# A change to a kernel

A Trainium2 kernel in raw Bass. Each change is traced through the code before it is run; then its result is given, and at the end why.

## The inputs

From the reference program:

~~~python
kernel_name = 'mk_hybrid_d1_jaxref_r8_90fca9'
~~~

The reference program's inputs, by name, type and shape:

~~~text
L0_attn_a_x: float32 [4, 1024, 128]
L0_attn_a_omega_proj_w: float32 [2016, 128]
L0_attn_a_omega_proj_b: float32 [2016]
L0_attn_a_omega_out_w: float32 [128, 64]
L0_attn_a_omega_out_b: float32 [128]
L0_attn_a_vq_proj_in_w: float32 [64, 128]
L0_attn_a_vq_proj_in_b: float32 [64]
L0_attn_a_vq_proj_out_w: float32 [128, 64]
L0_attn_a_vq_proj_out_b: float32 [128]
L0_attn_a_codebook: float32 [32, 64]
L0_attn_a_omega_mix: float32 []
L0_attn_a_vq_mix: float32 []
L0_attn_a_norm_w: float32 [128]
L0_attn_b_Wq: float32 [16, 8, 128]
L0_attn_b_bq: float32 [16, 8]
L0_attn_b_Wk: float32 [16, 8, 128]
L0_attn_b_bk: float32 [16, 8]
L0_attn_b_Wv: float32 [16, 8, 128]
L0_attn_b_bv: float32 [16, 8]
L0_attn_b_Wo: float32 [128, 128]
L0_attn_b_bo: float32 [128]
L0_ffn_router_w: float32 [8, 128]
L0_ffn_w1: float32 [8, 128, 256]
L0_ffn_w2: float32 [8, 256, 128]
~~~

## The kernel

This version passes the check below. Parts that the changes do not touch are left out, as marked.

~~~python
from contextlib import ExitStack
import concourse.bass as bass
from concourse import mybir
ALU = mybir.AluOpType
ACT = mybir.ActivationFunctionType
AX = mybir.AxisListType
F32 = mybir.dt.float32
F32R = mybir.dt.float32r
I32 = mybir.dt.int32
U32 = mybir.dt.uint32
P = 128
B, L, D = 4, 1024, 128
TPB = L // P
BLK = 512
NBLK = B * L // BLK
TPK = BLK // P
LNA = 4
RMA = 2
OD = 64
VD, VC = 64, 32
E, HID = 8, 256
CH = HID // P
H, DH = 16, 8
HG = 4
NG = H // HG
RB = 32
STEPS = 2 * TPB
BSTEPS = NG * STEPS
LN_EPS, RMS_EPS, NORM_EPS = 1e-5, 1e-6, 1e-12
RSQRT_MAGIC = 1597463007.0
OMEGA_HALF = OD * OD // 2
C_ID, C_NMQ, C_NMK, C_IOTA, C_ONE, C_END = 0, 128, 129, 130, 162, 163
def ds(start, n):
    return bass.ds(start, n)
class Chain:
    def __init__(self, eng, sem):
        self.eng, self.sem, self.n, self.base = eng, sem, 0, 0
    def __call__(self, ins):
        self.n += 1
        ins.then_inc(self.sem, 1)
        self.eng.wait_ge(self.sem, self.base + self.n)
    def enter(self, rounds_done, per_round):
        self.base, self.n0 = rounds_done * per_round, self.n
    def leave(self, rounds, per_round):
        assert self.n - self.n0 == per_round, (self.n - self.n0, per_round)
        self.base, self.n = 0, self.n0 + rounds * per_round
FFN_CHAIN = 23
ATT_CHAIN = 44
def hybrid_layer(nc, a, out):
    ctx = ExitStack()
    with ctx:
        def sb(name, shape, dt=F32):
            return ctx.enter_context(nc.sbuf_tensor(name, shape, dt))
        def ps(name, shape, dt=F32):
            return ctx.enter_context(nc.psum_tensor(name, shape, dt))
        def sem(name):
            return ctx.enter_context(nc.semaphore(name))
# ... lines 58 to 62 left out
        w2s = sb("w2s", [P, E * CH, D])
        Km = sb("Km", [P, NG, HG, L], F32R)
        Q = sb("Q", [P, NG, L], F32R)
        PB = sb("PB", [P, 2, HG, BLK])
        SC = sb("SC", [P, 4096])
        VH = sb("VH", [P, 2048])
        Vg = sb("Vg", [P, 2, TPB, HG, RB])
        Kst = sb("Kst", [P, BLK], F32R)
        tr = sb("tr", [P, BLK], F32R)
# ... lines 72 to 91 left out
        one = cst[:, C_ONE:C_END].rearrange("p (a b c) -> p a b c", a=1, b=1)
        relu_b, sq_b = PB[:, 0], PB[:, 1]
        hTa = PB[:].rearrange("p a j n -> p (a j n)")
        w_om = SC[:]
        ob = SC[:, 0:1024].rearrange("p (t c) -> p t c", c=P)
        oT2 = SC[:, 1024:2048]
        MX = SC[:, 2048:2560].rearrange("p (t c) -> p t c", c=P)
# ... lines 99 to 103 left out
        hbA = w2f.rearrange("p (r t d) -> p r t d", r=LNA, d=D)
        par_buf = (VH[:], w2f)
        Vst = VH[:, 0:1024]
        hf = VH[:, 1024:2048].rearrange("p (u n) -> p u n", u=2)
        w1f = VH[:]
        wqf = Vg[:].rearrange("p a t j r -> p (a t j r)")[:, 0:2 * NG * P]
        st = sb("st", [P, LNA * TPK, 6])
        mv = sb("mv", [P, LNA * TPK, 2])
        ve = sb("ve", [P, LNA * TPK])
        rs = sb("rs", [P, LNA * TPK])
        nt = sb("nt", [P, LNA * TPK])
        ssq = sb("ssq", [P, NBLK * TPK])
        hsum = sb("hsum", [P, NBLK])
        hm = sb("hm", [P, B])
        lgT = sb("lgT", [E, BLK])
        lg = sb("lg", [P, TPK, E])
        m8 = sb("m8", [P, TPK, 8])
        ix = sb("ix", [P, TPK, 8], U32)
        ixf = sb("ixf", [P, TPK, 2])
        dd = sb("dd", [P, TPK])
        ed = sb("ed", [P, TPK])
        eds = sb("eds", [P, TPK])
        pr = sb("pr", [P, 2, TPK])
        wa = sb("wa", [P, TPK, E])
        wb = sb("wb", [P, TPK, E])
        mxp = sb("mxp", [P, TPB, HG])
        rc = sb("rc", [P, TPK, HG])
        vgf = Vg[:].rearrange("p a t j r -> p (a t j r)")
        Ub = vgf[0:OD, 1024:1280].rearrange("p (b j) -> p b j", b=B)
        Nn = SC[0:OD, 1024:1280].rearrange("p (b j) -> p b j", b=B)
        Wout = vgf[0:OD, 1280:1408]
        Wouth = vgf[0:OD, 1408:1536]
        Mg = SC[:, 1536:2048].rearrange("p (b d) -> p b d", b=B)
        wpi = vgf[:, 1536:1600]
        wpo = vgf[0:VD, 1600:1728]
        code = vgf[0:VC, 1728:1792]
        coden = vgf[0:VC, 1792:1856]
        bpb = vgf[0:B, 1856:1920]
        crow = SC[:, 2048:2560].rearrange("p (b d) -> p b d", b=B)
        row = lgT[0:1, :].rearrange("p (k d) -> p k d", k=4)
        cbrow = vgf[0:1, 1920:2048]
        bpc = sb("bpc", [VD, 1])
        v4 = sb("v4", [B, VD])
        v4n = sb("v4n", [B, VD])
        vT = sb("vT", [VD, B])
        vqT = sb("vqT", [VD, B])
        vnT = sb("vnT", [VD, B])
        cnT = sb("cnT", [VD, VC])
        ssn = sb("ssn", [VC, 2])
        rsn = sb("rsn", [VC, 2])
        ntn = sb("ntn", [VC, 2])
        sc4 = sb("sc4", [B, VC])
        m84 = sb("m84", [B, 8])
        ix4 = sb("ix4", [B, 8], U32)
        if4 = sb("if4", [B, 1])
        oh = sb("oh", [B, VC])
        ohT = sb("ohT", [VC, B])
        pad = sb("pad", [1, 1])
        bvc = sb("bvc", [P, 1])
        mix = small[:, 0:1]
        vqm = small[:, 1:2]
        six = ps("six", [P, 6, BLK])
        big, s1 = six[:, 0:4], six[:, 4:6]
        se = six[:, 0:2]
        sm = six[:, 2:6].rearrange("p (r a) n -> p r (a n)", a=2)
        acc = ps("acc", [P, BLK])
        misc = ps("misc", [P, BLK])
        S = {n: sem(n) for n in (
            "x0_loaded", "x1_loaded", "x2_loaded", "x3_loaded", "cst_loaded", "w1_loaded", "w2_loaded",
            "wom_loaded", "vq_loaded", "attw_loaded", "wqk_loaded", "ub_loaded", "bu0_loaded", "bu1_loaded",
            "dve_step", "h_ready", "lnt_done", "ht_ready", "hlo_ready",
            "w1_split", "rw_split", "wqk_split", "km_zeroed", "pool_zeroed", "fills_done",
            "hm_ready", "vqp_done", "par_done", "par_taken", "ubt_done", "nn_ready", "om_done", "om_taken",
            "cn_ready", "cnt_done", "cnt_taken", "vsc_done", "oh_ready", "oht_done", "oht_taken", "code_done",
            "vq_ready", "crow_done", "crow_ready", "mg_ready", "cb_ready", "cbr_done", "cbr_taken", "cbb_done",
            "cbb_ready", "a2_done", "a2_sq", "t_ready", "x1_ready",
            "router_done", "lgt_stored", "lg_done", "lg_taken", "d_ready", "ed_ready",
            "hid_done", "relu_done", "sqv_done", "sqa_done", "y_done", "comb_done",
            "s2_done", "s1_done", "pv_done", "exp_done", "max_done", "acc_stored",
            "qkp_done", "qkp_taken", "qk_split", "km_stored", "mx_ready", "mxt_done", "q_shifted",
            "ot_done", "o_normed", "obt_done", "obt_stored", "wo_done", "x_added", "x_biased",
            "v_done", "v_stored", "vg_ready", "out_stored", "mx_zeroed")}
        G_ = S.__getitem__
        x_loaded = [G_(f"x{b}_loaded") for b in range(B)]
        block = ctx.enter_context(nc.Block())
        def ln_count(kind, n):
            return NBLK * kind + n + 1
        def bank_a1(n):
            return misc[:] if n % 2 == 0 else acc[:]
        @block.sync
        def _(sp):
            xv = a["x"].rearrange("b (p i) d -> p b (i d)", p=P)
            for b in range(B):
                sp.dma_start(x[:, b * L:(b + 1) * L], xv[:, b, :]).then_inc(x_loaded[b], 16)
                if b == 0:
                    sp.dma_start(cst[:], a["cst"]).then_inc(G_("cst_loaded"), 16)
            sp.dma_start(w1f.rearrange("p (e h) -> p e h", e=E),
                         a["w1"].rearrange("e d h -> d e h")).then_inc(G_("w1_loaded"), 16)
            sp.dma_start(w_om, a["w_om"]).then_inc(G_("wom_loaded"), 16)
            for dst, src in ((Wout, a["woutT"]), (wpi, a["wpiT"]), (wpo, a["wpoT"]), (code, a["cb"]),
                             (row[0:1, 0, :], a["bpo"]), (row[0:1, 1, :], a["bout"]), (row[0:1, 2, :], a["bo"]),
                             (bpc[:], a["bpi"].rearrange("a n -> n a")), (bpb, a["bpi"].broadcast_to([B, VD])),
                             (mix, a["mix"].broadcast_to([P, 1])), (vqm, a["vqm"].broadcast_to([P, 1])),
                             (nwb[:], a["nw"].broadcast_to([P, D])), (bvc[:], a["bv"].rearrange("a n -> n a"))):
                sp.dma_start(dst, src).then_inc(G_("vq_loaded"), 16)
            for dst, src in ((wqf[:, 0:NG * P], a["wqs"]), (wqf[:, NG * P:2 * NG * P], a["wks"]),
                             (rwf[:], a["rwT"])):
                sp.dma_start(dst, src).then_inc(G_("wqk_loaded"), 16)
            for dst, src in ((wvT[:], a["wvT"]), (woT[:], a["woT"]), (bqk[:, 0:NG], a["bqs"]),
                             (bqk[:, NG:2 * NG], a["bks"])):
                sp.dma_start(dst, src).then_inc(G_("attw_loaded"), 16)
            for hv in range(2):
                if hv == 0:
                    sp.wait_ge(G_("w1_split"), 2)
                else:
                    sp.wait_ge(G_("lnt_done"), NBLK)
                sp.dma_start(par_buf[hv][32:32 + B, :], a["b_om"][:, hv * OMEGA_HALF:(hv + 1) * OMEGA_HALF]
                             .broadcast_to([B, OMEGA_HALF])).then_inc(G_(f"bu{hv}_loaded"), 16)
            for hv in range(2):
                sp.wait_ge(G_("par_taken"), 4 * (hv + 1))
                for b in range(B):
                    sp.dma_start(Ub[hv * 32:(hv + 1) * 32, b, :],
                                 par_buf[hv][b:b + 1, :].rearrange("o (i j) -> o i j", j=OD)
                                 ).then_inc(G_("ub_loaded"), 16)
            sp.wait_ge(G_("ub_loaded"), 32 * B)
            sp.dma_start(w2s[:], a["w2"].rearrange("e (c h) d -> h (e c) d", c=CH)).then_inc(G_("w2_loaded"), 16)
            def spread_keys(done, g):
                for half in range(2):
                    sp.wait_ge(G_("qk_split"), 4 * done + 2 * half + 1)
                    for j in range(HG):
                        sp.dma_start(Km[RB * j:RB * (j + 1), g, j, half * BLK:(half + 1) * BLK].bitcast(F32),
                                     Kst[RB * j:RB * (j + 1), :].bitcast(F32)).then_inc(G_("km_stored"), 16)
            sp.wait_ge(G_("km_zeroed"), 1)
# ... lines 237 to 251 left out
        def _(pl):
# ... lines 253 to 262 left out
            for g in range(NG):
                ins = pl.memset(Km[:, g].bitcast(F32), 0.0)
            ins.then_inc(G_("km_zeroed"), 1)
            def residual_add(n):
                pl.wait_ge(G_("t_ready"), n + 1)
                pl.tensor_tensor(x[:, n * BLK:(n + 1) * BLK], x[:, n * BLK:(n + 1) * BLK], tA[:, n % 2, :],
                                 ALU.add).then_inc(G_("x1_ready"), 1)
            def low_part(kind, n):
                m = NBLK * (kind - 1) + n + 1
                pl.wait_ge(G_("ht_ready"), ln_count(kind, n))
                pl.tensor_tensor(hTl[:, ds((n % 4) * BLK, BLK)], hf_block(n), hTh[:, ds((n % 4) * BLK, BLK)]
                                 .bitcast(F32), ALU.subtract).then_inc(G_("hlo_ready"), 1)
                return m
            def hf_block(n):
                return VH[:, ds(1024 + (n % 2) * BLK, BLK)]
# ... lines 278 to 294 left out
            def bias_block(n):
                pl.wait_ge(G_("h_ready"), ln_count(2, n))
                xb = x[:, ds(n * BLK, BLK)].rearrange("p (t c) -> p t c", c=D)
                pl.tensor_tensor(xb, xb, cbb[:].rearrange("p (o c) -> p o c", o=1).broadcast_to([P, TPK, D]),
                                 ALU.add).then_inc(G_("x_biased"), 1)
            def group_values(g):
                v = Vst.rearrange("p (t h d) -> p t h d", t=TPB, d=DH)[:, :, HG * g:HG * (g + 1), :]
                pl.tensor_tensor(Vg[:, g % 2, :, :, 0:DH], v, one.broadcast_to([P, TPB, HG, DH]), ALU.mult).then_inc(G_("vg_ready"), 1)
            low_part(2, 0)
            low_part(2, 1)
# ... lines 305 to 309 left out
            bias_block(1)
            def attention_batch(b, last):
                group_values(1)
                if not last:
                    for u in range(2):
                        low_part(2, 2 * b + 2 + u)
                        bias_block(2 * b + 2 + u)
                for g in (2, 3):
                    pl.wait_ge(G_("pv_done"), BSTEPS * b + STEPS * (g - 1))
                    group_values(g)
                if not last:
                    pl.wait_ge(G_("v_stored"), 2 * b + 4)
                    pl.wait_ge(G_("pv_done"), BSTEPS * b + STEPS * 3)
                    group_values(0)
                if not last:
                    pl.wait_ge(G_("pv_done"), BSTEPS * b + BSTEPS)
            with pl.Fori(0, B - 1) as b:
                attention_batch(b, False)
# ... lines 328 to 332 left out
        def _(act):
            def ht_out(kind, n, guard=None):
                act.wait_ge(G_("lnt_done"), ln_count(kind, n))
                if guard is not None:
                    act.wait_ge(*guard)
                act.activation(VH[:, ds(1024 + (n % 2) * BLK, BLK)], misc[:], ACT.Copy)
                act.activation(hTh[:, ds((n % 4) * BLK, BLK)], misc[:], ACT.Copy).then_inc(G_("ht_ready"), 1)
# ... lines 340 to 354 left out
            def lo_free(kind, n):
                return G_("hlo_ready"), NBLK * (kind - 1) + n - 1
            def experts_block(f, n, last, beside=None):
                N = NBLK * f + n
                act.wait_ge(G_("router_done"), N + 1)
                act.activation(lgT[:], s1[0:E, 0, :], ACT.Copy).then_inc(G_("lgt_stored"), 1)
                for e in range(E):
# ... lines 362 to 364 left out
                        if c == 0 and not (f == 0 and n_is(n, 0) and e < 2):
                            act.wait_ge(G_("sqv_done"), E * N + e - 1)
                        act.activation(relu_b[:, q % 4, :], big[:, q % 2, :], ACT.Relu
                                       ).then_inc(G_("relu_done"), 1)
                    act.wait_ge(G_("relu_done"), CH * E * N + CH * e + 2)
                    if not (f == 0 and n_is(n, 0) and e < 2):
                        act.wait_ge(G_("y_done"), E * N + e - 1)
                    act.activation(sq_b[:, 2 * (e % 2) + 1, :], relu_b[:, (CH * e + 1) % 4, :], ACT.Square
                                   ).then_inc(G_("sqa_done"), 1)
                    if e == 1:
                        act.wait_ge(G_("d_ready"), N + 1)
                        act.activation(ed[:], dd[:], ACT.Exp).then_inc(G_("ed_ready"), 1)
                    if e == 6 and not last:
                        ht_out(2 * f + 1, n + 1, lo_free(2 * f + 1, n + 1))
                    if beside:
                        beside(e)
            def n_is(n, v):
                return isinstance(n, int) and n == v
            def experts(f):
                experts_block(f, 0, False, attention_end if f else None)
                with act.Fori(1, NBLK - 1) as n:
                    experts_block(f, n, False)
                experts_block(f, NBLK - 1, True, None if f else attention_start)
            def attention_start(e):
                if e == 0:
                    act.wait_ge(G_("attw_loaded"), 64)
                    act.activation(bqs, bqk[:, 0:NG], ACT.Copy, scale=DH ** -0.5).then_inc(G_("cb_ready"), 1)
                    act.wait_ge(G_("cb_ready"), 1)
                elif e in (1, 5):
                    ht_out(2, e // 5)
                elif e in (3, 4, 7):
                    proj_out(0, {3: 0, 4: 1, 7: 2}[e], 0)
            def attention_end(e):
                if e in (2, 3):
                    output_rows(B - 1, e - 2)
            def proj_out(count, task, g):
                act.wait_ge(G_("qkp_done"), count + task + 1)
                if not (isinstance(count, int) and count + task < 1):
                    act.wait_ge(G_("qk_split"), count + task)
                bias = bqs[:, g:g + 1] if task % 2 else bqk[:, NG + g:NG + g + 1]
                scale = DH ** -0.5 if task % 2 else 1.0
                act.activation(qf[:, task % 2, :], misc[:], ACT.Identity, bias=bias, scale=scale)
                act.activation(tr[:], misc[:], ACT.Identity, bias=bias, scale=scale
                               ).then_inc(G_("qkp_taken"), 1)
            def v_out(count, r):
                act.wait_ge(G_("v_done"), count + r + 1)
                act.activation(Vst[:, r * BLK:(r + 1) * BLK], misc[:], ACT.Copy).then_inc(G_("v_stored"), 1)
            bqs = small[:, 8:8 + NG]
            experts(0)
            proj_out(0, 3, 0)
            for r in range(2):
                v_out(0, r)
            for t in range(4):
                proj_out(4, t, 1)
            def output_rows(b, r):
                act.wait_ge(G_("obt_done"), 2 * b + r + 1)
                act.activation(oT2[:, r * BLK:(r + 1) * BLK], misc[:], ACT.Copy).then_inc(G_("obt_stored"), 1)
            def attention_batch(b, first, last):
                for k in range(BSTEPS):
                    g, kk = divmod(k, STEPS)
                    for j in range(HG):
                        act.wait_ge(G_("s2_done"), HG * (BSTEPS * b + k) + j + 1)
                        if j == 0 and not (first and k < 2):
                            act.wait_ge(G_("pv_done"), BSTEPS * b + k - 1)
                        act.activation(PB[:, k % 2, j, :], se[:, j % 2, :], ACT.Exp).then_inc(G_("exp_done"), 1)
                    if kk in (0, 8) and k > 0:
                        acc_out(b, k // 8 - 1, first)
                    if k == 0 and not first:
                        acc_out(b - 1, 7)
                    if k in (3, 8) and not first:
                        output_rows(b - 1, k // 8)
                    if kk in (4, 5, 6, 7) and not (last and g >= 2):
                        proj_out(4 * (4 * b + g + 2), kk - 4, (g + 2) % NG)
                    if not last and g == 3 and kk in (9, 10):
                        if kk == 9:
                            act.wait_ge(G_("vg_ready"), 4 * b + 4)
                        v_out(2 * b + 2, kk - 9)
                    if not last and g in (0, 1) and kk == 14:
                        ht_out(2, 2 * b + 2 + g, (G_("hlo_ready"), NBLK + 2 * b + 1 + g))
                    if last and g == 3 and kk == 9:
                        ht_out(3, 0, (G_("v_done"), 2 * B))
            def acc_out(b, i, first=False):
                act.wait_ge(G_("pv_done"), BSTEPS * b + 8 * (i + 1))
                if not (first and i == 0):
                    act.wait_ge(G_("ot_done"), 8 * b + i)
                act.activation(accS, acc[:], ACT.Copy).then_inc(G_("acc_stored"), 1)
            attention_batch(0, True, False)
            with act.Fori(1, B - 1) as b:
                attention_batch(b, False, False)
            attention_batch(B - 1, False, True)
            acc_out(B - 1, 7)
            experts(1)
        @block.vector
        def _(dve):
            link = Chain(dve, G_("dve_step"))
            def rsqrt(v, y, t):
                yi = y.bitcast(I32)
                link(dve.tensor_scalar(yi, v.bitcast(I32), 1, None, ALU.arith_shift_right))
                link(dve.tensor_scalar(yi, yi, -1.0, RSQRT_MAGIC, ALU.mult, ALU.add))
                for _ in range(3):
                    link(dve.tensor_tensor(t, y, y, ALU.mult))
                    link(dve.scalar_tensor_tensor(out=t, in0=t, scalar=-0.5, in1=v, op0=ALU.mult, op1=ALU.mult))
                    link(dve.scalar_tensor_tensor(out=y, in0=t, scalar=1.5, in1=y, op0=ALU.add, op1=ALU.mult))
            def ln_stats(n, tiles=TPK):
                for i in range(tiles):
                    ins = dve.bn_stats(st[:, i, :], x[:, ds(n * BLK + i * D, D)])
                link(ins)
                dve.memset(pad[:], 0.0)
                for i in range(tiles):
                    ins = dve.bn_aggr(mv[:, i, :], st[:, i, :])
                link(ins)
                link(dve.tensor_scalar(ve[:, 0:tiles], mv[:, 0:tiles, 1], LN_EPS, None, ALU.add))
            def ln_rsqrt(tiles=TPK):
                rsqrt(ve[:, 0:tiles], rs[:, 0:tiles], nt[:, 0:tiles])
            def ln_apply(n, dst, k):
                for i in range(TPK):
                    c = k * TPK + i
                    ins = dve.tensor_scalar(dst[:, i, :], x[:, ds(n * BLK + i * D, D)], mv[:, c, 0:1],
                                            rs[:, c:c + 1], ALU.subtract, ALU.mult)
                ins.then_inc(G_("h_ready"), 1)
            def ln_norm(kind, n):
                if not (kind == 1 and n_is(n, 0)):
                    dve.wait_ge(G_("lnt_done"), ln_count(kind, n) - 1)
                ln_apply(n, hb, 0)
            def layer_norm(kind, n):
                ln_stats(n)
                ln_rsqrt()
                ln_norm(kind, n)
            def n_is(n, v):
                return isinstance(n, int) and n == v
            def over_b(ap):
                return ap.broadcast_to([ap.shape[0], B, D])
# ... lines 497 to 522 left out
            def omega_params(c):
                dve.wait_ge(G_(f"bu{c // 4}_loaded"), 16)
                dve.wait_ge(G_("par_done"), c + 1)
                buf, cols = par_buf[c // 4], slice((c % 4) * BLK, (c % 4 + 1) * BLK)
                dve.tensor_tensor(buf[0:B, cols], big[0:B, c % 4, :], buf[32:32 + B, cols], ALU.add
                                  ).then_inc(G_("par_taken"), 1)
# ... lines 529 to 568 left out
            for s in range(3):
# ... lines 570 to 572 left out
                if s == 0:
                    dve.scalar_tensor_tensor(out=y, in0=z, scalar=1.0 / 6.0, in1=over_b(Wouth.rearrange(
                        "p (o d) -> p o d", o=1)), op0=ALU.mult, op1=ALU.add).then_inc(G_("om_taken"), 1)
                elif s == 1:
                    dve.tensor_tensor(y, z, over_b(Wout.rearrange("p (o d) -> p o d", o=1)), ALU.add
                                      ).then_inc(G_("om_taken"), 1)
                else:
                    link(dve.tensor_tensor(y, z, over_b(Wout.rearrange("p (o d) -> p o d", o=1)), ALU.add))
            dve.scalar_tensor_tensor(out=Mg[0:OD], in0=Mg[0:OD], scalar=mix[0:OD, :], in1=over_b(idb[0:OD]),
# ... lines 582 to 600 left out
            def add_expert(f, n, e):
                N = NBLK * f + n
                dve.wait_ge(G_("y_done"), E * N + e + 1)
                if not (f == 0 and n_is(n, 0) and e == 0):
                    dve.wait_ge(G_("comb_done"), E * N + e)
                for i in range(TPK):
                    xt = x[:, ds(n * BLK + i * D, D)]
                    ins = dve.scalar_tensor_tensor(out=xt, in0=big[:, 2 + e % 2, i * D:(i + 1) * D],
                                                   scalar=wexp[:, i * E + e:i * E + e + 1], in1=xt,
                                                   op0=ALU.mult, op1=ALU.add)
                ins.then_inc(G_("comb_done"), 1)
# ... lines 612 to 627 left out
                link(dve.tensor_scalar(eds[:], ed[:], 1.0, None, ALU.add))
                link(dve.reciprocal(pr[:, 0, :], eds[:]))
                link(dve.tensor_tensor(pr[:, 1, :], ed[:], pr[:, 0, :], ALU.mult))
                io = iota[:, 0:E].rearrange("p (o e) -> p o e", o=1).broadcast_to([P, TPK, E])
                for s, w in enumerate((wa, wb)):
                    ins = dve.tensor_tensor(w[:], io, ixf[:, :, s:s + 1].broadcast_to([P, TPK, E]), ALU.is_equal)
                link(ins)
                for s, w in enumerate((wa, wb)):
                    ins = dve.tensor_tensor(w[:], w[:], pr[:, s, :].rearrange("p (t o) -> p t o", o=1)
                                            .broadcast_to([P, TPK, E]), ALU.mult)
                link(ins)
                link(dve.tensor_tensor(wexp[:], wa[:].rearrange("p t e -> p (t e)"),
                                       wb[:].rearrange("p t e -> p (t e)"), ALU.add))
            def experts_block(f, n, last, beside=None):
                N = NBLK * f + n
                for e in range(E):
                    dve.wait_ge(G_("relu_done"), CH * E * N + CH * e + 1)
                    if not (f == 0 and n_is(n, 0) and e < 2):
                        dve.wait_ge(G_("y_done"), E * N + e - 1)
                    rl = relu_b[:, (CH * e) % 4, :]
                    dve.tensor_tensor(sq_b[:, 2 * (e % 2), :], rl, rl, ALU.mult).then_inc(G_("sqv_done"), 1)
                    if e == 0 and not n_is(n, 0):
                        add_expert(f, n - 1, E - 1)
                    if e == 1:
                        top_two(N)
                        expert_weights(N)
                    if e == 2:
                        add_expert(f, n, 0)
                    if e >= 2:
                        add_expert(f, n, e - 1)
                    if not last and e == 3:
                        if f == 0:
                            dve.wait_ge(G_("x1_ready"), NBLK)
                        ln_stats(n + 1)
                    if not last and e == 4:
                        ln_rsqrt()
                    if not last and e == 5:
                        ln_norm(2 * f + 1, n + 1)
                    if beside:
                        beside(e)
            def experts(f):
                experts_block(f, 0, False, attention_end if f else None)
                with dve.Fori(1, NBLK - 1) as n:
                    link.enter(n - 1, FFN_CHAIN)
                    experts_block(f, n, False)
                    link.leave(NBLK - 2, FFN_CHAIN)
                experts_block(f, NBLK - 1, True, None if f else attention_start)
                add_expert(f, NBLK - 1, E - 1)
            def attention_start(e):
                if e == 0:
                    layer_norm(2, 0)
                elif e == 2:
                    ln_stats(1)
                elif e == 3:
                    ln_rsqrt()
                    ln_norm(2, 1)
                    split_out(0, 0, 0)
                elif e == 4:
                    split_out(0, 1, 0)
                elif e == 7:
                    split_out(0, 2, 0)
            def attention_end(e):
                if e == 0:
                    normalise(B - 1, 7)
                elif e in (4, 5):
                    add_output(B - 1, e - 4)
            def split_out(count, task, g):
                dve.wait_ge(G_("qkp_taken"), count + task + 1)
                u = task // 2
                if task % 2:
                    dst, mask = Q[:, g, u * BLK:(u + 1) * BLK], nmq
                else:
                    dst, mask = Kst[:], nmk
                    if not (isinstance(count, int) and count + task == 0):
                        dve.wait_ge(G_("km_stored"), count * 32 + u * 64)
                dve.scalar_tensor_tensor(out=dst, in0=tr[:].bitcast(F32), scalar=mask, in1=qf[:, task % 2, :],
                                         op0=ALU.mult, op1=ALU.add).then_inc(G_("qk_split"), 1)
            def maxima(count, kk):
                for i in range(2):
                    t, j = kk // 2, 2 * (kk % 2) + i
                    dve.wait_ge(G_("s1_done"), count + 2 * kk + i + 1)
                    dve.reduce_max(mxp[:, t, j:j + 1], sm[:, i, :], AX.X).then_inc(G_("max_done"), 1)
            def minus_max(count, half):
                dve.wait_ge(G_("max_done"), count + STEPS * (half + 1))
                mh = MX.rearrange("p t (j r) -> p t j r", r=RB)
                mq = mxp[:, TPK * half:TPK * (half + 1)]
                link(dve.tensor_scalar(mh[:, :, :, 24].bitcast(F32R), mq, -1.0, None, ALU.mult))
                dve.scalar_tensor_tensor(out=mh[:, :, :, 25], in0=mq, scalar=-1.0, in1=mh[:, :, :, 24],
                                         op0=ALU.mult, op1=ALU.subtract).then_inc(G_("mx_ready"), 1)
            def shift_queries(count, g, half):
                dve.wait_ge(G_("mxt_done"), count + half + 1)
                qh = Q[:, g, half * BLK:(half + 1) * BLK]
                dve.tensor_tensor(qh, misc[:], qh.bitcast(F32), ALU.add).then_inc(G_("q_shifted"), 1)
            def normalise(b, i):
                g, u = i // 2, i % 2
                dve.wait_ge(G_("ot_done"), 8 * b + i + 1)
                o4 = misc[:].rearrange("p (t j r) -> p t j r", t=TPK, r=RB)
                link(dve.reciprocal(rc[:], o4[:, :, :, DH]))
                dst = ob[:, TPK * u:TPK * (u + 1), HG * DH * g:HG * DH * (g + 1)]
                dve.tensor_tensor(dst.rearrange("p t (j d) -> p t j d", d=DH), o4[:, :, :, 0:DH],
                                  rc[:].rearrange("p t (j o) -> p t j o", o=1).broadcast_to([P, TPK, HG, DH]),
                                  ALU.mult).then_inc(G_("o_normed"), 1)
            experts(0)
            dve.wait_ge(G_("mx_zeroed"), 1)
            split_out(0, 3, 0)
            for kk in range(STEPS):
                maxima(0, kk)
                if kk in (2, 4, 6, 8):
                    split_out(4, kk // 2 - 1, 1)
                if kk == 7:
                    minus_max(0, 0)
                if kk == 10:
                    shift_queries(0, 0, 0)
            minus_max(0, 1)
            def add_output(b, r):
                dve.wait_ge(G_("wo_done"), 2 * b + r + 1)
                dve.wait_ge(G_("x_biased"), 2 * b + r + 1)
                xb = x[:, ds(b * L + r * BLK, BLK)]
                dve.tensor_tensor(xb, misc[:], xb, ALU.add).then_inc(G_("x_added"), 1)
            def attention_batch(b, first, last):
                for k in range(BSTEPS):
                    g, kk = divmod(k, STEPS)
                    more = not (last and g == 3)
                    nxt = 4 * b + g + 1
                    if k == 1 and not first:
                        normalise(b - 1, 7)
                    if kk == 2:
                        shift_queries(2 * (4 * b + g), g, 1)
                    if kk == 3 and g > 0:
                        normalise(b, 2 * g - 1)
                    if k in (9, 10) and not first:
                        add_output(b - 1, k - 9)
                    if kk == 11 and more:
                        shift_queries(2 * nxt, (g + 1) % NG, 0)
                    if kk == 12:
                        normalise(b, 2 * g)
                    if more:
                        maxima(2 * STEPS * nxt, kk)
                    if kk in (4, 5, 6, 7) and not (last and g >= 2):
                        split_out(4 * (4 * b + g + 2), kk - 4, (g + 2) % NG)
                    if kk == 8 and more:
                        minus_max(2 * STEPS * nxt, 0)
                    if kk == 15 and more:
                        minus_max(2 * STEPS * nxt, 1)
                    if not last and g in (0, 1):
                        n = 2 * b + 2 + g
                        if kk == 8:
# ... lines 775 to 777 left out
                        if kk == 12:
                            ln_norm(2, n)
                    if last and g == 3 and kk == 4:
                        layer_norm(3, 0)
            attention_batch(0, True, False)
# ... lines 783 to 789 left out
        def _(pe):
            def ln_transpose(kind, n):
                pe.wait_ge(G_("h_ready"), ln_count(kind, n))
                for i in range(TPK):
                    ins = pe.transpose(misc[:, i * P:(i + 1) * P], hb[:, i, :], ident)
                ins.then_inc(G_("lnt_done"), 1)
# ... lines 796 to 815 left out
            def omega_params(c):
                if c >= 4:
                    pe.wait_ge(G_("par_taken"), c - 3)
                pe.matmul(big[0:B, c % 4, :], hm[:], w_om[:, c * BLK:(c + 1) * BLK], start=True, stop=True
                          ).then_inc(G_("par_done"), 1)
# ... lines 821 to 845 left out
            for s in range(3):
                if s:
                    pe.wait_ge(G_("om_taken"), s)
                for b in range(B):
                    ins = pe.matmul(acc[0:OD, b * D:(b + 1) * D], Nn[:, b, :], Wout if s == 0 else Mg[0:OD, b, :],
                                    start=True, stop=True)
                ins.then_inc(G_("om_done"), 1)
            pe.wait_ge(G_("crow_ready"), 1)
            pe.wait_ge(G_("mg_ready"), 1)
            for n in range(NBLK):
                if n >= 4:
                    pe.wait_ge(G_("t_ready"), n - 3)
                for i in range(TPK):
                    T = n * TPK + i
# ... lines 860 to 866 left out
            def n_is(n, v):
                return isinstance(n, int) and n == v
            def three(dst, wh, wl, hoff, width=BLK):
                hh, hl = hTh[:, ds(hoff, width)], hTl[:, ds(hoff, width)]
                pe.matmul(dst, wh, hh, start=True, stop=False)
                pe.matmul(dst, wl, hh, start=False, stop=False)
                return pe.matmul(dst, wh, hl, start=False, stop=True)
            def expert_out(N, e):
                pe.wait_ge(G_("sqv_done"), E * N + e + 1)
                pe.wait_ge(G_("sqa_done"), E * N + e + 1)
                if not (n_is(N, 0) and e < 2):
                    pe.wait_ge(G_("comb_done"), E * N + e - 1)
                for i in range(TPK):
                    for c in range(CH):
                        ins = pe.matmul(big[:, 2 + e % 2, i * D:(i + 1) * D],
                                        sq_b[:, 2 * (e % 2) + c, i * P:(i + 1) * P], w2s[:, CH * e + c, :],
                                        start=(c == 0), stop=(c == CH - 1))
                ins.then_inc(G_("y_done"), 1)
            def experts_block(f, n, last, beside=None):
                N = NBLK * f + n
# ... lines 887 to 889 left out
                for e in range(E):
# ... lines 891 to 907 left out
                    if e > 0:
                        expert_out(N, e - 1)
                    if e == 6 and not last:
                        pe.wait_ge(G_("ht_ready"), ln_count(2 * f + 1, n))
                        ln_transpose(2 * f + 1, n + 1)
                    if beside:
                        beside(e)
            def experts(f):
                if f == 0:
                    pe.wait_ge(G_("rw_split"), 2)
                    pe.wait_ge(G_("w1_split"), 2)
                    pe.wait_ge(G_("w2_loaded"), 16)
                experts_block(f, 0, False, attention_end if f else None)
                with pe.Fori(1, NBLK - 1) as n:
                    experts_block(f, n, False)
                experts_block(f, NBLK - 1, True, None if f else attention_start)
                expert_out(NBLK * f + NBLK - 1, E - 1)
            def attention_start(e):
                if e == 0:
                    pe.wait_ge(G_("wqk_split"), 4)
                    ln_transpose(2, 0)
                elif e == 2:
                    pe.wait_ge(G_("hlo_ready"), NBLK + 1)
                    project(0, 0, 0, 0)
                elif e == 3:
                    pe.wait_ge(G_("qkp_taken"), 1)
                    project(0, 1, 0, 0)
                elif e == 4:
                    pe.wait_ge(G_("qkp_taken"), 2)
                    ln_transpose(2, 1)
                elif e == 6:
                    pe.wait_ge(G_("hlo_ready"), NBLK + 2)
                    project(0, 2, 0, 0)
                elif e == 7:
                    pe.wait_ge(G_("qkp_taken"), 3)
                    project(0, 3, 0, 0)
            def attention_end(e):
                if e == 0:
                    turn_output(B - 1, 7)
                elif e == 1:
                    pe.wait_ge(G_("o_normed"), 8 * B)
                    output_transpose(B - 1, 0)
                elif e == 2:
                    pe.wait_ge(G_("obt_stored"), 2 * B - 1)
                    output_transpose(B - 1, 1)
                elif e == 3:
                    output_times_wo(B - 1, 0)
                elif e == 4:
                    pe.wait_ge(G_("x_added"), 2 * B - 1)
                    output_times_wo(B - 1, 1)
                elif e == 5:
                    pe.wait_ge(G_("x_added"), 2 * B)
            def project(count, task, g, b):
                wh, wl = ((wkh, wkl), (wqh, wql))[task % 2]
                three(misc[:], wh[:, g, :], wl[:, g, :], (b % 2) * 2 * BLK + (task // 2) * BLK
                      ).then_inc(G_("qkp_done"), 1)
            def values(r):
                for i in range(TPK):
                    ins = pe.matmul(misc[:, i * P:(i + 1) * P], hf[:, r, i * P:(i + 1) * P], wvT[:],
                                    start=True, stop=True)
                ins.then_inc(G_("v_done"), 1)
            def first_pass(count, g, kk, i):
                t, j = kk // 2, 2 * (kk % 2) + i
                if not (isinstance(count, int) and count == 0 and kk == 0):
                    pe.wait_ge(G_("max_done"), count + 2 * kk + i - 1)
                for th in range(2):
                    ins = pe.matmul(sm[:, i, th * BLK:(th + 1) * BLK], Q[:, g, t * P:(t + 1) * P],
                                    Km[:, g, j, th * BLK:(th + 1) * BLK], start=True, stop=True)
                ins.then_inc(G_("s1_done"), 1)
            def turn_maxima(count, half):
                pe.wait_ge(G_("mx_ready"), count + half + 1)
                for i in range(TPK):
                    ins = pe.transpose(misc[:, i * P:(i + 1) * P], MX[:, i, :], ident)
                ins.then_inc(G_("mxt_done"), 1)
            def turn_output(b, i):
                pe.wait_ge(G_("acc_stored"), 8 * b + i + 1)
                for t in range(TPK):
                    ins = pe.transpose(misc[:, t * P:(t + 1) * P], accS[:, t * P:(t + 1) * P], ident)
                ins.then_inc(G_("ot_done"), 1)
            def group_ready(done, g):
                pe.wait_ge(G_("qk_split"), 4 * done + 4)
                pe.wait_ge(G_("km_stored"), 128 * done + 128)
            experts(0)
            pe.wait_ge(G_("comb_done"), E * NBLK)
            pe.wait_ge(G_("qkp_taken"), 4)
            values(0)
            group_ready(0, 0)
            for kk in range(STEPS):
                if kk == 0:
                    pe.wait_ge(G_("v_stored"), 1)
                    values(1)
                elif kk == 1:
                    pe.wait_ge(G_("v_stored"), 2)
                    project(4, 0, 1, 0)
                elif kk in (3, 5, 7):
                    pe.wait_ge(G_("qkp_taken"), 4 + kk // 2)
                    project(4, kk // 2, 1, 0)
                elif kk == 10:
                    pe.wait_ge(G_("qkp_taken"), 8)
                    turn_maxima(0, 0)
                for i in range(2):
                    first_pass(0, 0, kk, i)
            pe.wait_ge(G_("q_shifted"), 1)
            def output_transpose(b, r):
                for t in range(TPK):
                    ins = pe.transpose(misc[:, t * P:(t + 1) * P], ob[:, TPK * r + t, :], ident)
                ins.then_inc(G_("obt_done"), 1)
            def output_times_wo(b, r):
                if r == 0:
                    pe.wait_ge(G_("obt_stored"), 2 * b + 2)
                for t in range(TPK):
                    c = (TPK * r + t) * P
                    ins = pe.matmul(misc[:, t * P:(t + 1) * P], oT2[:, c:c + P], woT[:], start=True, stop=True)
                ins.then_inc(G_("wo_done"), 1)
            def attention_batch(b, first, last):
                prev = None if first else (G_("o_normed"), 8 * b - 1)
                for k in range(BSTEPS):
                    g, kk = divmod(k, STEPS)
                    Gn = 4 * b + g
                    more = not (last and g == 3)
                    u, t = divmod(kk, TPB)
                    def second_pass(j):
                        if not (first and k == 0 and j < 2):
                            pe.wait_ge(G_("exp_done"), HG * (BSTEPS * b + k) + j - 1)
                        pe.matmul(se[:, j % 2, :], Km[:, g, j, t * P:(t + 1) * P],
                                  Q[:, g, u * BLK:(u + 1) * BLK], start=True, stop=True
                                  ).then_inc(G_("s2_done"), 1)
                    if kk == 0:
                        pe.wait_ge(G_("q_shifted"), 2 * Gn + 1)
                        if more:
                            group_ready(Gn + 1, (g + 1) % NG)
                    if kk == 8:
                        pe.wait_ge(G_("q_shifted"), 2 * Gn + 2)
                    second_pass(0)
                    second_pass(1)
                    if k > 0:
                        times_values(b, k - 1, first)
                    elif not first:
                        times_values(b - 1, BSTEPS - 1)
                    second_pass(2)
                    second_pass(3)
                    task = None
                    if kk == 2:
                        task = (turn_maxima, (2 * Gn, 1), "q_shifted", 2 * Gn + 2)
                    if kk == 3 and g > 0:
                        task = (turn_output, (b, 2 * g - 1), "o_normed", 8 * b + 2 * g)
                    if not first and k == 1:
                        task = (turn_output, (b - 1, 7), "o_normed", 8 * b)
                    if not first and k in (3, 8):
                        task = (output_transpose, (b - 1, k // 8), "obt_stored", 2 * b - 1 + k // 8)
                    if not first and k in (9, 10):
                        task = (output_times_wo, (b - 1, k - 9), "x_added", 2 * b + k - 10)
                    if kk in (4, 5, 6, 7) and not (last and g >= 2):
                        if g == 2 and kk == 4:
                            pe.wait_ge(G_("hlo_ready"), NBLK + 2 * b + 4)
                        task = (project, (0, kk - 4, (g + 2) % NG, b + g // 2), "qkp_taken", 4 * (Gn + 2) + kk - 3)
                    if kk in (9, 10) and g == 3 and not last:
                        task = (values, (kk - 9,), "v_stored", 2 * b + 3 + kk - 9)
                    if kk == 11 and more:
                        task = (turn_maxima, (2 * (Gn + 1), 0), "q_shifted", 2 * (Gn + 1) + 1)
                    if last and g == 3 and kk == 8:
                        task = (ln_transpose, (3, 0), "ht_ready", ln_count(3, 0))
                    if kk == 14 and g < 2 and not last:
                        task = (ln_transpose, (2, 2 * b + 2 + g), "ht_ready", ln_count(2, 2 * b + 2 + g))
                    if kk == 12:
                        task = (turn_output, (b, 2 * g), "o_normed", 8 * b + 2 * g + 1)
                    if task:
                        if prev is not None:
                            pe.wait_ge(*prev)
                        task[0](*task[1])
                        prev = (G_(task[2]), task[3])
                    if more:
                        first_pass(2 * STEPS * (Gn + 1), (g + 1) % NG, kk, 0)
                        first_pass(2 * STEPS * (Gn + 1), (g + 1) % NG, kk, 1)
            def times_values(b, k, first=False):
                g, kk = divmod(k, STEPS)
                t = kk % TPB
                pe.wait_ge(G_("exp_done"), HG * (BSTEPS * b + k + 1))
                if kk == 0:
                    pe.wait_ge(G_("vg_ready"), 4 * b + g + 1)
                if t == 0 and not (first and k == 0):
                    pe.wait_ge(G_("acc_stored"), 8 * b + k // 8)
                for j in range(HG):
                    ins = pe.matmul(acc[RB * j:RB * (j + 1), :], Vg[:, g % 2, t, j, :], PB[:, k % 2, j, :],
                                    start=(t == 0), stop=(t == TPB - 1))
                ins.then_inc(G_("pv_done"), 1)
            attention_batch(0, True, False)
            with pe.Fori(1, B - 1) as b:
                attention_batch(b, False, False)
            attention_batch(B - 1, False, True)
            times_values(B - 1, BSTEPS - 1)
            pe.wait_ge(G_("o_normed"), 8 * B - 1)
            experts(1)
def kernel(**inputs):
    import numpy as np
    import concourse.bacc as bacc
# ... lines 1104 to 1111 left out
    def stacked(w):
        o = np.zeros((D, NG, HG, RB), np.float32)
        t = w.reshape(NG, HG, DH, D).transpose(3, 0, 1, 2)
        for k in range(3):
            o[:, :, :, k * DH:(k + 1) * DH] = t
        return o.reshape(D, NG * P)
    def stacked_bias(v, one):
        o = np.zeros((NG, HG, RB), np.float32)
        for k in range(3):
            o[:, :, k * DH:(k + 1) * DH] = v.reshape(NG, HG, DH)
        o[:, :, 3 * DH:3 * DH + 2] = one
        return o.reshape(NG, P).T
# ... lines 1124 to 1145 left out
    for name, v in arrays.items():
        v = np.ascontiguousarray(v)
        feeds[f"in_{name}"] = v
        aps[name] = nc.dram_tensor(f"in_{name}", v.shape, mybir.dt.from_np(v.dtype), kind="ExternalInput").ap()
    res = nc.dram_tensor("out_0", (B, L, D), F32, kind="ExternalOutput").ap()
# ... lines 1151 to 1154 left out
~~~

## The check

Each version is built for the chip and then run in the instruction-level simulator with its race detector on. The run must end, and the outputs must be finite and agree with the reference within bounds. A version can fail by a data race, a semaphore race, a deadlock, NaN or inf, wrong values, a read of memory that it has not written, or a refusal by the build. The simulator fills memory that was never written with NaN and refuses most reads of bytes that still belong to an earlier tile.

## Change 1, to the kernel above

~~~diff
--- before.py
+++ after.py
@@ -165,6 +165,7 @@
         six = ps("six", [P, 6, BLK])
         big, s1 = six[:, 0:4], six[:, 4:6]
         se = six[:, 0:2]
+        sl = six[:, 0:HG]
         sm = six[:, 2:6].rearrange("p (r a) n -> p r (a n)", a=2)
         acc = ps("acc", [P, BLK])
         misc = ps("misc", [P, BLK])
@@ -426,7 +427,8 @@
                         act.wait_ge(G_("s2_done"), HG * (BSTEPS * b + k) + j + 1)
                         if j == 0 and not (first and k < 2):
                             act.wait_ge(G_("pv_done"), BSTEPS * b + k - 1)
-                        act.activation(PB[:, k % 2, j, :], se[:, j % 2, :], ACT.Exp).then_inc(G_("exp_done"), 1)
+                        scores = sl[:, j, :] if last and g == NG - 1 else se[:, j % 2, :]
+                        act.activation(PB[:, k % 2, j, :], scores, ACT.Exp).then_inc(G_("exp_done"), 1)
                     if kk in (0, 8) and k > 0:
                         acc_out(b, k // 8 - 1, first)
                     if k == 0 and not first:
@@ -689,8 +691,8 @@
             def attention_end(e):
                 if e == 0:
                     normalise(B - 1, 7)
-                elif e in (4, 5):
-                    add_output(B - 1, e - 4)
+                elif e in (3, 4):
+                    add_output(B - 1, e - 3)
             def split_out(count, task, g):
                 dve.wait_ge(G_("qkp_taken"), count + task + 1)
                 u = task // 2
@@ -1027,15 +1029,19 @@
                     more = not (last and g == 3)
                     u, t = divmod(kk, TPB)
                     def second_pass(j):
+                        banks = 2 if more else HG
                         if not (first and k == 0 and j < 2):
-                            pe.wait_ge(G_("exp_done"), HG * (BSTEPS * b + k) + j - 1)
-                        pe.matmul(se[:, j % 2, :], Km[:, g, j, t * P:(t + 1) * P],
+                            free = banks if kk or j > 1 else 2
+                            pe.wait_ge(G_("exp_done"), HG * (BSTEPS * b + k) + j - free + 1)
+                        pe.matmul(sl[:, j % banks, :], Km[:, g, j, t * P:(t + 1) * P],
                                   Q[:, g, u * BLK:(u + 1) * BLK], start=True, stop=True
                                   ).then_inc(G_("s2_done"), 1)
                     if kk == 0:
                         pe.wait_ge(G_("q_shifted"), 2 * Gn + 1)
                         if more:
                             group_ready(Gn + 1, (g + 1) % NG)
+                        else:
+                            pe.wait_ge(G_("max_done"), 2 * STEPS * NG * B)
                     if kk == 8:
                         pe.wait_ge(G_("q_shifted"), 2 * Gn + 2)
                     second_pass(0)
~~~

### Trace

1. The diff, in order.
   - PSUM view `sl = six[:, 0:HG]`: banks 0 to 3 of `six`. It overlaps `se` (banks 0, 1) and the first half of `sm` (banks 2 to 5).
   - ACT: the Exp source is `sl[:, j, :]` when `last and g == NG - 1`, else `se[:, j % 2, :]`.
   - DVE `attention_end`: `add_output(B - 1, r)` moves from e = 4, 5 to e = 3, 4. It touches `misc`, `x`, `wo_done`, `x_biased`, `x_added`.
   - PE `second_pass`: `banks` is 2 or 4, the `exp_done` threshold uses `free`, and the destination is `sl[:, j % banks, :]`.
   - PE, at kk = 0 with `more` false: a new wait for `max_done` at 2 * STEPS * NG * B.

2. Shapes and legality. `six` is [128, 6, 512] fp32, one 2 KiB bank per middle index. `sl[:, j, :]` is one whole bank, so each matmul still writes 512 fp32 columns in one bank. ACT may read PSUM. `sl` is only a view, so no space is added. HG = 4 and NG = 4, and `sl` is defined before the engine blocks.

3. Do both engines pick the same bank? PE uses four banks when `more` is false, that is `last and g == 3`. ACT uses `sl` when `last and g == NG - 1`, the same condition. There both use bank j. Elsewhere PE uses `j % 2` through `sl`, the same banks as `se[:, j % 2]`. The `Fori` bodies pass last = False on both engines, so they stay on banks 0 and 1.

4. Thresholds outside the last group. With banks = 2, `free` is 2 in either branch, so the wait is HG*K + j - 1, where K = BSTEPS*b + k. That is the old value, and the guard for the first two passes is unchanged.

5. Thresholds on entry to the last group: b = 3, k = 48, K = 240, base 960.
   - j = 0: free = 2, wait 959. Bank 0 was last filled by score 958 (k = 47, j = 2), whose Exp brings the count to 959. Closed.
   - j = 1: free = 2, wait 960. Bank 1 held score 959, whose Exp brings 960. Closed.
   - j = 2: free = 4, wait 962 - 3 = 959. This says nothing about bank 2, whose earlier reader is a `reduce_max`; step 6 takes that.
   - j = 3: wait 960, bank 3, the same question.

6. Can a matmul into bank 2 or 3 meet `reduce_max` still reading `sm`? Each group does 16 * 2 = 32 maxima. Group 0 runs before the batches, and groups 1 to 15 run inside them, giving 512 increments. The new wait is 2 * 16 * 4 * 4 = 512. It stands before `second_pass(0)` at k = 48. Every maximum has then completed, since the increment is on the `reduce_max` itself, and no `first_pass` follows because `more` is false. The Trainium skill's PSUM page makes two engines on one bank and quadrant at once an error, reads included; this wait rules that out.

7. Can that wait hang? The last maxima run on DVE at k = 47, kk = 15, and need `s1_done` 512. PE issues those two `first_pass` calls at the end of k = 47, before the new wait. On DVE, besides `s1_done` for the earlier maxima and DVE's own `max_done` and `dve_step` counts, the waits before them in that group are on `mxt_done`, `ot_done` and `qkp_taken`-style counts from PE tasks at kk ≤ 12, all earlier in PE order. `shift_queries` at kk = 11 is fed by `turn_maxima` at kk = 11. 512 is reached.

8. Steady state. At k = 49, j = 0: m = 964, wait 961, so Exp 960, bank 0's previous reader, is done. j = 3: m = 967, wait 964, Exp 963 on bank 3 is done. At k = 63 (K = 255), j = 0: m = 1020, wait 1017, Exp 1016 done. Each bank's prior reader is covered exactly. The other direction is ACT's `s2_done` wait at HG*K + j + 1, which requires the very matmul that fills the bank.

9. Does the looser lead break `PB` or `acc`? ACT still waits for `pv_done` K - 1 before refilling `PB[:, k % 2]`, and `times_values` still waits for HG*(K_prev + 1) Exps. PE meets it between `second_pass(1)` and `second_pass(2)`, so PE gains at most a few scores of lead. `Q` half 1 is guarded at kk = 8 by `q_shifted`, unchanged. `misc` tasks keep their `prev` waits.

10. Handover to `experts(1)`. `big` is banks 0 to 3 too. Before it, `times_values(B - 1, BSTEPS - 1)` waits for `exp_done` 4 * 256 = 1024, so the last Exp reads of banks 0 to 3 are over before PE writes hidden values or y. Banks 4 and 5 (`s1`) were last read by the maxima, now even explicitly finished. The head of PE `experts_block` is left out, but it follows that wait in queue order.

11. The moved `add_output`: first block, f = 1, n = 0, N = 8, E*N = 64. Question: does DVE at e = 3 wait for something PE gives only after DVE goes on?
   - DVE e = 3 does its square (`sqv_done` 68), `add_expert` for e = 2, `ln_stats(1)`, then waits for `wo_done` 7.
   - PE e = 3 does `expert_out(8, 2)`, needing `sqv_done` 67, `sqa_done` 67 and `comb_done` 65, all from e ≤ 2 work. It then does `output_times_wo(3, 0)`, waiting for `obt_stored` 8.
   - ACT gives `obt_stored` 8 in its e = 3 `beside`, after `obt_done` 8 from PE e = 2. Its own e = 3 waits shown are `sqv_done` 66 and `y_done` 66, already available; neither needs `x_added`.
   So `wo_done` 7 arrives and DVE posts `x_added` 7.

12. e = 4: PE `expert_out(8, 3)` needs `sqv_done` 68 (posted before DVE's new wait) and `comb_done` 66 (DVE e = 2). Then PE waits `x_added` 7 and issues `output_times_wo(3, 1)`. DVE e = 4 needs `y_done` 68 for expert 3, from that `expert_out`, then `ln_rsqrt`, then `wo_done` 8. PE e = 5 waits `x_added` 8. No cycle on the printed waits; a few PE and ACT hidden-matmul lines at each e are left out and are not changed.

13. Data of the moved reads. `misc` is overwritten by the second product only after `x_added` 7, and by `ln_transpose` at e = 6 only after `x_added` 8. `x` blocks 6 and 7 are written, while neighbours touch blocks 0 and 1. `x_biased` 7 and 8 still guard Pool's bias. `add_output` uses no `link`, and block 0 is outside the `Fori`, so FFN_CHAIN is untouched.

14. Weighing. The riskiest new access is the matmul of k = 48, j = 2 into bank 2, closed by `pe.wait_ge(G_("max_done"), 2 * STEPS * NG * B)` at exactly 512. The second is the mixed 2-to-4 bank change for banks 0 and 1, closed by `free = banks if kk or j > 1 else 2`. The move of `add_output` meets its producers in order. No fault was found, so the forecast is a pass.

Verdict before the run: it passes the check (chance of passing: 95 in 100).

### Result

The version passed the check.

## Why change 1 passed

A near version failed with a data race:

~~~text
PsumBankConflict: PSUM bank conflict (core 0): PE WRITE(six) and the earlier DVE READ(six) both use PSUM bank 2, partitions 0-31, and nothing orders them: the earlier instruction is DVE instruction #1868 and engine PE is only synchronized with DVE instructions through #1867.
Prior Instruction I-6981 : DVE TensorReduce wait:S[s1_done]>=511 out=[dt.float32@mxp_set+30:[[32, 128], [1, 1]]] in=[dt.float32@six_set+1024:[[3072, 128], [1, 1024]]] op=AluOpType.max axis=AxisListType.X  update:S[max_done]++1
[cut]
~~~

From that version to this one:

~~~diff
--- before.py
+++ after.py
@@ -1041,4 +1041,6 @@
                         if more:
                             group_ready(Gn + 1, (g + 1) % NG)
+                        else:
+                            pe.wait_ge(G_("max_done"), 2 * STEPS * NG * B)
                     if kk == 8:
                         pe.wait_ge(G_("q_shifted"), 2 * Gn + 2)
~~~

The weak point is the first use of banks 2 and 3 by the second pass, at the last batch's k = 48. With `free = 4`, j = 2 waits only for `exp_done` 959, and that count says nothing of DVE, which reads those banks through `sm` in `maxima`. The near version shows the gap.

Its message names the `reduce_max` with `s1_done` >= 511, which is `maxima(480, 15)` with i = 0. The output `mxp_set+30` is t = 7, j = 2, and the input is 1024 elements from `six_set+1024`, banks 2 and 3. PE's last related wait was in `first_pass` at kk = 15, i = 1: `max_done` 480 + 30 + 1 - 1 = 510. DVE's 511th maximum was therefore unordered against the PE write to bank 2.

The added line is `pe.wait_ge(G_("max_done"), 2 * STEPS * NG * B)`, which is 2 * 16 * 4 * 4 = 512. The hazard needs 511, so 512 covers it. Both missing maxima come from `first_pass` calls already issued at k = 47, so the wait ends. The deciding rule is the skill's: PSUM is guarded by bank and quadrant, reads included. The message applies it.

Banks 0 and 1 are kept right by `free = banks if kk or j > 1 else 2`, which gives 959 and 960 at entry. The earlier `add_output` still waits for `wo_done` 7 and 8, which PE reaches without needing later DVE work.

The trace in hindsight. The forecast was right. Step 6 decided it, with step 7 for the absence of a hang.

Step 7 is false where it puts "`qkp_taken`-style counts" among DVE's waits "in that group". For the last batch's g = 2, `not (last and g >= 2)` is false, so `split_out` does not run and the group has no such wait. The conclusion stands. Step 11 lists `sqv_done` 66 and `y_done` 66 as ACT's printed waits at e = 3 and omits a third, `relu_done` 136. ACT itself posts that count, so nothing changes.

The counts 959, 960, 961, 964, 1017 and 1024 recount correctly.

Steps 10 and 12 rest in part on lines that are left out: the head of PE `experts_block` and the hidden-matmul lines. The pass settles in the simulator that the earlier `add_output` neither hangs nor races. A chip run is not run.

To carry over. When an engine's score buffer grows over PSUM banks that another engine's reduction has just read, check that the writer's wait covers the last of those reads, because a count from a different reader that has not waited for them, directly or through another engine's count, does not. Compare the needed number with the last wait already made, here 511 against 510.
